# A change to a kernel

A Trainium2 kernel in raw Bass. Each change is traced through the code before it is run; then its result is given, and at the end why.

## The inputs

From the reference program:

~~~python
kernel_name = 'mk_adj_ffn_d1_adj_r2_51ba83'
~~~

The reference program's inputs, by name, type and shape:

~~~text
x: float32 [10000, 128]
adj: float32 [10000, 10000]
L0_gnn_item_feat: float32 [10000, 128]
L0_gnn_W_item: float32 [128, 128]
L0_gnn_b_item: float32 [128]
L0_gnn_W_user: float32 [128, 128]
L0_gnn_b_user: float32 [128]
L0_ffn_gate_w: float32 [128, 8]
L0_ffn_gate_b: float32 [8]
L0_ffn_W1: float32 [8, 128, 256]
L0_ffn_b1: float32 [8, 256]
L0_ffn_W2: float32 [8, 256, 128]
L0_ffn_b2: float32 [8, 128]
~~~

## The kernel

This version passes the check below. Parts that the changes do not touch are left out, as marked.

~~~python
import concourse.bass as bass
from concourse import mybir
from contextlib import ExitStack
import numpy as np
P = 128
N = 10000
D = 128
E = 8
H = 256
HH = H // P
T = 500
NB = N // T
Q = 4
TQ = T // Q
KT = N // P
KREM = N - KT * P
CT = 2
NC = KT // CT
NPOS = NC + 1
RAW = 8
SPL = 4
GT = 3
GD = GT * D
NG = KT // GT
NPAIR = NG // 2
ISLOTS = 5
HBANKS = 4
# ... lines 28 to 33 stand in the diff
    return min(NG + 1, 2 * p // GT + HBANKS) if p >= 0 else 0
def groups_at(p):
    return range(groups_by(p - 1), groups_by(p))
# ... lines 37 to 54 stand in the diff
    ACT = mybir.ActivationFunctionType
    AX = mybir.AxisListType
    with ExitStack() as ctx:
        def sb(name, shape, dt=fp32):
            return ctx.enter_context(nc.sbuf_tensor(name, shape, dt))
        def bank(name):
            return ctx.enter_context(nc.psum_tensor(name, [P, 512], fp32))
# ... lines 62 to 73 stand in the diff
        gate_b_sb = sb("gate_b_sb", [P, Q * E])
# ... lines 75 to 93 stand in the diff
        xr_sb = sb("xr_sb", [P, Q * D])
        xt_sb = sb("xt_sb", [P, Q * D])
        stats_sb = [sb(f"stats_sb{n}", [TQ, Q * 6]) for n in range(2)]
# ... lines 97 to 103 left out
        sum_sb = sb("sum_sb", [TQ, Q])
        inv_sb = sb("inv_sb", [TQ, Q])
# ... lines 106 to 142 stand in the diff
        lo_ready = sem("lo_ready")
        adj_used = sem("adj_used")
# ... lines 145 to 152 left out
        u_kept = sem("u_kept")
        u_dense = sem("u_dense")
# ... lines 155 to 161 stand in the diff
        t_var = sem("t_var")
        t_rstd = sem("t_rstd")
        t_normed = sem("t_normed")
        t_back = sem("t_back")
        xn_hi_ready = sem("xn_hi_ready")
        xn_ready = sem("xn_ready")
        xn_lo_ready = sem("xn_lo_ready")
        logits_done = sem("logits_done")
        gate_step = sem("gate_step")
        shift_ready = sem("shift_ready")
        exp_ready = sem("exp_ready")
# ... lines 173 to 189 stand in the diff
            return ap.bitcast(fp32)
# ... lines 191 to 210 stand in the diff
                if c >= ISLOTS:
                    sp.wait_ge(h_product, 2 * (c - ISLOTS) + 2)
# ... lines 213 to 230 stand in the diff
                sp.dma_start(x_sb[:, :], xT[i]).then_inc(x_landed, 16)
            for p in range(NPOS):
# ... lines 233 to 235 left out
                    load_items(p // 3 + 2)
                load_step(0, p)
# ... lines 238 to 244 stand in the diff
                        sp.wait_ge(u_turned, i)
                        load_xr(i)
# ... lines 247 to 258 stand in the diff
            def user(i):
                pool.wait_ge(u_var, i + 1)
                nc.gpsimd.tensor_tensor(rstd_sb[0][:, :], var_sb[0][:, :], power_sb[:, :], ALU.pow).then_inc(u_rstd, 1)
            def tail(i):
                pool.wait_ge(t_var, i)
# ... lines 264 to 281 stand in the diff
            def h_hi_group(g):
                if g < NG:
# ... lines 284 to 296 stand in the diff
                n, odd = divmod(p - W_SPLIT, 2)
                if p >= W_SPLIT and odd == 0 and n < len(weight_parts):
                    hi, _, landed = weight_parts[n]
                    if n < len(w1_pieces):
                        act.wait_ge(const_landed, N_CONST)
                    else:
                        act.wait_ge(w2_landed[n - len(w1_pieces)], 16)
                    nc.scalar.activation(hi, landed, ACT.Copy).then_inc(w_hi_ready, 1)
            def user(i, p):
                if p == A_USER:
                    act.wait_ge(u_turned, i + 1)
                    nc.scalar.activation(xn_sb[:, :], ps_x[:, 0:T], ACT.Copy).then_inc(u_kept, 1)
            def tail(i, p):
# ... lines 310 to 359 stand in the diff
                    split_hi(i, p)
                    if not with_tail:
                        for g in groups_split_at(p):
                            h_hi_group(g)
                        weights(p)
                    if with_tail:
                        tail(i, p)
                    if with_finish:
                        experts(i - 1, p + NPOS)
                        if p == A_STORE:
                            finish(i)
                    if with_tail:
# ... lines 372 to 378 stand in the diff
            for p in range(NPOS):
                tail(NB, p)
# ... lines 381 to 386 left out
            finish(NB + 1)
            act.wait_ge(stored, 16 * NB)
# ... lines 389 to 407 stand in the diff
                                        ALU.subtract).then_inc(h_ready, 1)
            def h_lo_group(g):
# ... lines 410 to 434 stand in the diff
                last.then_inc(stats_done, 1)
                dve.wait_ge(stats_done, count)
                nc.vector.memset(var_sb[n][:, :], 0.0).then_inc(var_clear, 1)
                for q in range(Q):
                    last = nc.vector.bn_aggr(mv_sb[n][:, q * 2:(q + 1) * 2], stats_sb[n][:, q * 6:(q + 1) * 6])
                last.then_inc(moments_done, 1)
                dve.wait_ge(moments_done, count)
                nc.vector.tensor_scalar(var_sb[n][:, :], quarters(mv_sb[n][:, :], 2)[:, :, 1], EPS, None,
                                        ALU.add).then_inc(var_done, 1)
            def normalise(n, out, rows, done):
                for q in range(Q):
                    last = nc.vector.tensor_scalar(out[:, q * D:(q + 1) * D], rows[:, q * D:(q + 1) * D],
                                                   mv_sb[n][:, 2 * q:2 * q + 1], rstd_sb[n][:, q:q + 1],
                                                   ALU.subtract, ALU.mult)
                last.then_inc(done, 1)
            def user(i, p):
                if p == V_USTATS:
                    dve.wait_ge(xr_landed, i * 16 + 16)
                    moments(0, xr_sb[0:TQ, :], u_stats, u_moments, u_var, i + 1)
                if p == V_UNORM:
                    dve.wait_ge(u_rstd, i + 1)
                    normalise(0, xr_sb[0:TQ, :], xr_sb[0:TQ, :], u_normed)
            def tail(i, p):
# ... lines 458 to 475 stand in the diff
                prob = quarters(prob_sb[:, :], E)
                if p == V_LOGITS:
                    dve.wait_ge(logits_done, i)
                    nc.vector.tensor_tensor(logit_sb[:, :], ps_g[0:TQ, 0:Q * E], gate_b_sb[0:TQ, :], ALU.add).then_inc(gate_step, 1)
# ... lines 480 to 482 left out
                    nc.vector.tensor_tensor(quarters(shift_sb[:, :], E), by_e, top_sb[:, :].unsqueeze(2).to_broadcast([TQ, Q, E]),
                                            ALU.subtract).then_inc(shift_ready, 1)
# ... lines 485 to 501 left out
                if p == V_RANK:
                    dve.wait_ge(gate_step, step + 7)
                    nc.vector.tensor_tensor(quarters(eq_sb, E * E), quarters(eq_sb, E * E),
                                            before_sb[0:TQ, :].unsqueeze(1).to_broadcast([TQ, Q, E * E]),
                                            ALU.mult).then_inc(gate_step, 1)
                    dve.wait_ge(gate_step, step + 8)
                    nc.vector.tensor_tensor(gt_sb, gt_sb, eq_sb, ALU.add).then_inc(gate_step, 1)
                if p == V_WEIGHT:
                    dve.wait_ge(gate_step, step + 9)
                    nc.vector.tensor_reduce(rank_sb[:, :], gt_sb.rearrange("p (c f) -> p c f", f=E),
                                            AX.X, ALU.add).then_inc(rank_ready, 1)
# ... lines 513 to 545 stand in the diff
                    if not with_tail:
                        for g in groups_split_at(p):
                            h_lo_group(g)
                        weights(p)
                    if with_tail:
# ... lines 551 to 558 stand in the diff
            one_pass(0, False, False)
            one_pass(1, True, False)
            with dve.Fori(2, NB) as i:
                one_pass(i, True, True)
# ... lines 563 to 574 stand in the diff
            def h_group(g):
                b, c, half = g % HBANKS, g // 2, g % 2
                tiles = GT if g < NG else 1
                if half == 0:
                    pe.wait_ge(item_landed[c % ISLOTS], 16 * (c // ISLOTS + 1))
                if g >= HBANKS:
                    pe.wait_ge(h_ready, g - HBANKS + 1)
                for k in range(tiles):
                    at = half * GD + k * P
# ... lines 584 to 591 stand in the diff
                    h_group(g)
                pe.wait_ge(h_ready, min((CT * p + CT - 1) // GT, NG) + 1 if p < NC else NG + 1)
# ... lines 594 to 601 stand in the diff
                    m_hi = a_hi[q][:, c * T:(c + 1) * T]
# ... lines 603 to 609 stand in the diff
                    last = nc.tensor.transpose(ps_x[:, q * TQ:(q + 1) * TQ], rows[0:TQ, q * D:(q + 1) * D],
                                               ident_sb[0:TQ, 0:TQ])
                last.then_inc(done, 1)
# ... lines 613 to 635 stand in the diff
                    pe.wait_ge(x1_ready, i)
                    for q in range(Q):
                        last = nc.tensor.transpose(ps_v[0:TQ, q * D:(q + 1) * D], x1_sb[:, q * TQ:(q + 1) * TQ],
                                                   ident_sb[:, :])
                    last.then_inc(t_turned, 1)
                if p == T_BACK:
                    pe.wait_ge(t_normed, i)
# ... lines 643 to 649 left out
                if p == T_TRANS:
                    pe.wait_ge(cw_ready, i)
                    for q in range(Q):
                        last = nc.tensor.transpose(ps_g[0:E, q * TQ:(q + 1) * TQ], cw_sb[:, q * E:(q + 1) * E],
                                                   ident_sb[0:TQ, 0:TQ])
                    last.then_inc(cwT_done, 1)
            def experts(i, p):
                if p in STARTS:
                    e = STARTS.index(p)
# ... lines 659 to 687 stand in the diff
                        pe.wait_ge(relu_ready, i)
                    if not with_tail:
                        h_for(p)
                    if not with_tail and p == U_DENSE:
                        pe.wait_ge(const_landed, N_CONST)
                    adj_step(i, p)
                    if with_tail:
                        tail(i, p)
                    if with_finish:
                        experts(i - 1, p + NPOS)
                    if with_tail:
# ... lines 699 to 705 stand in the diff
            for p in range(NPOS):
                tail(NB, p)
# ... lines 708 to 711 left out
def kernel(x, adj, L0_gnn_item_feat, L0_gnn_W_item, L0_gnn_b_item, L0_gnn_W_user, L0_gnn_b_user, L0_ffn_gate_w,
# ... lines 713 to 717 left out
    x, adj, item, w_item, b_item, w_user, b_user, gate_w, gate_b, w1, b1, w2, b2 = (
        _np.asarray(a) for a in (x, adj, L0_gnn_item_feat, L0_gnn_W_item, L0_gnn_b_item, L0_gnn_W_user, L0_gnn_b_user,
# ... lines 720 to 739 stand in the diff
        "b_user": b_user.reshape(D, 1),
        "gate_w": gate_w,
        "gate_b_rows": _np.broadcast_to(_np.tile(gate_b, Q), (P, Q * E)),
# ... lines 743 to 752 stand in the diff
    args = [nc.dram_tensor(name, a.shape, _mybir.dt.from_np(a.dtype), kind="ExternalInput").ap()
            for name, a in arrays.items()]
# ... lines 755 to 758 left out
~~~

## The check

Each version is built for the chip and then run in the instruction-level simulator with its race detector on. The run must end, and the outputs must be finite and agree with the reference within bounds. A version can fail by a data race, a semaphore race, a deadlock, NaN or inf, wrong values, a read of memory that it has not written, or a refusal by the build. The simulator fills memory that was never written with NaN and refuses most reads of bytes that still belong to an earlier tile. The race detector takes semaphore waits and drains, with what follows from them, as order. Queue order serves between TensorE's matmuls and transposes, except in the row-tile case below; on another engine it does not order a compute instruction's write after an earlier compute instruction's read, whatever the distance. It also counts as data races, when nothing orders them, two engines on one PSUM bank and 32-partition quadrant, reads included; two matmuls from different row tiles of one tiling mode into one bank and quadrant; and two Pool instructions in which different Q7 cores both read or both write the same 16 partitions, the cores being counted from each operand's start partition. A wait on an engine's compute instruction covers its earlier compute instructions. Most reads of SBUF or PSUM bytes last written under another tensor's name are refused, padding included.

## Change 1, to the kernel above

~~~diff
--- before.py
+++ after.py
@@ -28,6 +28,8 @@
 EPS = 1e-5
 LO_ROW = 32
 GS = 9
+LO_REST = 2 * LO_ROW
+REST = LO_REST + KREM
 assert NC * CT == KT and NG * GT == KT and NPAIR * 2 == NG
 assert NPOS % RAW == 0 and NPOS % SPL == 0
 def groups_by(p):
@@ -37,18 +39,24 @@
 HLAG = 3
 def groups_split_at(p):
     return groups_at(0) if p == 0 else groups_at(p - HLAG) if p > HLAG else ()
-T_TURN, T_BACK, T_GATE, T_TRANS = 2, 10, 13, 23
+T_TURN, T_BACK, T_GATE, T_TRANS = 2, 9, 13, 23
 U_TURN, U_DENSE = 35, 38
-STARTS = (27, 31, 35, 39, 44, 49, 54, 59)
-NSPLIT = 6
-DOWN = [8 if e < NSPLIT else 6 for e in range(E)]
+STARTS = tuple(range(14, 14 + 5 * E, 5))
+DOWNS = tuple(p + 8 for p in STARTS)
+SCALES = (32, 34, 37, 40, 45, 50, 55, 60)
+ADDS = tuple(p + 1 for p in SCALES)
+SPREADS = 4
+S_SPREAD = (34, 34, 34, 35, 40, 45, 49, 54)
 W_SPLIT = 16
-AHEAD = 2
-A_RELU, A_TOKEN, A_NORM, A_EXP, A_SPLIT, A_SPREAD, A_STORE, A_KEEP, A_USER, A_FFN, A_SCALED = 2, 5, 12, 17, 25, 26, 31, 37, 38, 4, 6
-V_X1, V_STATS, V_NORM, V_LO, V_FINISH, V_USTATS, V_UNORM, V_FFN, V_SCALED = 2, 7, 9, 25, 29, 12, 34, 4, 7
-V_LOGITS, V_PROB, V_COMPARE, V_RANK, V_WEIGHT, V_SPREAD = 16, 18, 20, 21, 22, 26
+A_RELU, A_NORM, A_XN, A_EXP, A_SPREAD, A_SEND, A_STORE, A_USER, A_FFN, A_SCALED = 2, 11, 12, 17, 26, 27, 30, 38, 4, 6
+V_X1, V_STATS, V_NORM, V_LO, V_USTATS, V_UNORM, V_SCALED = 2, 5, 8, 12, 13, 34, 7
+V_LOGITS, V_PROB, V_COMPARE, V_RANK, V_WEIGHT = 16, 18, 20, 21, 22
+P_TAIL, P_USER = 6, 14
+def since(engine, semaphore, count):
+    if not isinstance(count, int) or count > 0:
+        engine.wait_ge(semaphore, count)
 def build(nc, adj_main, adj_rem, xT, xR, itemT, item_rem, w_itemT, b_item, w_userT, b_user, gate_w,
-          gate_b_rows, w1, b1, w2, b2, ident, before, pick, outT):
+          gate_b_rows, w1, b1, w2, b2, ident, before, outT):
     fp32 = mybir.dt.float32
     fp32r = mybir.dt.float32r
     ALU = mybir.AluOpType
@@ -62,12 +70,11 @@
         def sem(name):
             return ctx.enter_context(nc.semaphore(name))
         h_hi = sb("h_hi", [P, (KT + 1) * D], fp32r)
-        h_lo = sb("h_lo", [P, (KT + 1) * D], fp32r)
+        h_lo = sb("h_lo", [P, KT * D], fp32r)
         with ExitStack() as whole:
             raw = [whole.enter_context(nc.sbuf_tensor(f"raw{s}", [P, CT * T], fp32)) for s in range(RAW)]
         a_lo = [sb(f"a_lo{s}", [P, CT * T], fp32r) for s in range(RAW)]
         a_hi = [sb(f"a_hi{s}", [P, CT * T], fp32r) for s in range(SPL)]
-        w_item_sb = sb("w_item_sb", [P, D])
         w_user_sb = sb("w_user_sb", [P, D])
         b_user_sb = sb("b_user_sb", [P, 1])
         gate_w_sb = sb("gate_w_sb", [P, E])
@@ -75,19 +82,16 @@
         w1_hi = sb("w1_hi", [P, E * H], fp32r)
         w1_lo = sb("w1_lo", [P, E * H], fp32r)
         b1_sb = sb("b1_sb", [P, E * HH])
-        w2_hi = sb("w2_hi", [P, NSPLIT * HH * D], fp32r)
-        w2_lo = sb("w2_lo", [P, NSPLIT * HH * D], fp32r)
-        w2_sb = sb("w2_sb", [P, (E - NSPLIT) * HH * D])
-        b2_hi = sb("b2_hi", [P, D], fp32r)
-        b2_lo = sb("b2_lo", [P, D], fp32r)
+        w2_hi = sb("w2_hi", [P, E * HH * D], fp32r)
+        w2_lo = sb("w2_lo", [P, E * HH * D], fp32r)
+        b2_sb = sb("b2_sb", [P, E])
         ident_sb = sb("ident_sb", [P, P])
         before_sb = sb("before_sb", [P, E * E])
-        pick_sb = sb("pick_sb", [P, E * P], fp32r)
         power_sb = sb("power_sb", [TQ, Q])
         x_sb = sb("x_sb", [P, T])
         r_sb = sb("r_sb", [P, T])
         x1_sb = sb("x1_sb", [P, T])
-        x1_kept = sb("x1_kept", [P, T])
+        o_sb = sb("o_sb", [P, T])
         xn_sb = sb("xn_sb", [P, T])
         xn_hi = sb("xn_hi", [P, T], fp32r)
         xn_lo = sb("xn_lo", [P, T], fp32r)
@@ -106,37 +110,41 @@
         prob_sb = sb("prob_sb", [TQ, Q * E])
         rank_sb = sb("rank_sb", [TQ, Q * E])
         cw_sb = sb("cw_sb", [TQ, Q * E])
-        cw_parts = sb("cw_parts", [P, T], fp32r)
-        g_sb = [sb(f"g_sb{j}", [P, T]) for j in range(HH)]
+        cwT_sb = sb("cwT_sb", [E, T])
+        with ExitStack() as whole:
+            g_sb = [[whole.enter_context(nc.sbuf_tensor(f"g_sb{s}_{j}", [P, T], fp32)) for j in range(HH)] for s in range(2)]
+        g_lo = [[sb(f"g_lo{s}_{j}", [P, T], fp32r) for j in range(HH)] for s in range(2)]
         with ExitStack() as first_pass:
             items = [first_pass.enter_context(nc.sbuf_tensor(f"items{s}", [P, 2 * GD], fp32)) for s in range(ISLOTS)]
-        gs_hi = [[sb(f"gs_hi{s}_{j}", [P, T], fp32r) for j in range(HH)] for s in range(2)]
-        gs_sb = [sb(f"gs_sb{j}", [P, T]) for j in range(HH)]
-        gs_lo = [sb(f"gs_lo{j}", [P, T], fp32r) for j in range(HH)]
-        o_sb = r_sb
+            w_item_sb = first_pass.enter_context(nc.sbuf_tensor("w_item_sb", [P, D], fp32))
+            ones_sb = first_pass.enter_context(nc.sbuf_tensor("ones_sb", [P, P], fp32r))
+            bias_rows = first_pass.enter_context(nc.sbuf_tensor("bias_rows", [P, GD], fp32r))
+        g_hi = [[sb(f"g_hi{s}_{j}", [P, T], fp32r) for j in range(HH)] for s in range(2)]
+        spread_sb = [sb(f"spread_sb{s}", [P, T]) for s in range(SPREADS)]
+        t_sb = [sb(f"t_sb{s}", [P, T]) for s in range(2)]
+        scales = nc.dram_tensor("scales", (E, T), fp32).ap()
         gt_sb = xt_sb[0:TQ, 0:Q * E * E]
         eq_sb = xt_sb[0:TQ, Q * E * E:2 * Q * E * E]
         acc = bank("acc")
         ps_x = bank("ps_x")
         ps_v = bank("ps_v")
         ps_g = bank("ps_g")
-        ps_w = bank("ps_w")
         ps_z = [bank(f"ps_z{j}") for j in range(HH)]
-        ps_y = bank("ps_y")
-        ps_h = [ps_v, ps_g, ps_w, ps_z[0]]
+        ps_y = [bank(f"ps_y{s}") for s in range(2)]
+        ps_h = [ps_v, ps_g, ps_y[0], ps_z[0]]
         w_item_landed = sem("w_item_landed")
         b_item_landed = sem("b_item_landed")
-        pick_landed = [sem(f"pick_landed{n}") for n in range(2)]
         const_landed = sem("const_landed")
         item_landed = [sem(f"item_landed{s}") for s in range(ISLOTS)]
         bias_hi_ready = sem("bias_hi_ready")
+        rest_ready = sem("rest_ready")
         bias_ready = sem("bias_ready")
         h_product = sem("h_product")
         h_hi_ready = sem("h_hi_ready")
         h_ready = sem("h_ready")
         w_hi_ready = sem("w_hi_ready")
         w_ready = sem("w_ready")
-        w2_landed = [sem(f"w2_landed{n}") for n in range(-(-NSPLIT * HH * D // T))]
+        w2_landed = [sem(f"w2_landed{n}") for n in range(-(-E * HH * D // T))]
         power_ready = sem("power_ready")
         raw_landed = [sem(f"raw_landed{s}") for s in range(RAW)]
         hi_ready = sem("hi_ready")
@@ -155,7 +163,6 @@
         relu_ready = sem("relu_ready")
         x1_ready = sem("x1_ready")
         t_turned = sem("t_turned")
-        xt_ready = sem("xt_ready")
         t_stats = sem("t_stats")
         t_moments = sem("t_moments")
         var_clear = sem("var_clear")
@@ -173,17 +180,16 @@
         rank_ready = sem("rank_ready")
         cw_ready = sem("cw_ready")
         cwT_done = sem("cwT_done")
-        cw_hi_ready = sem("cw_hi_ready")
-        parts_ready = sem("parts_ready")
+        cwT_ready = sem("cwT_ready")
+        cw_stored = sem("cw_stored")
+        spread_landed = [sem(f"spread_landed{s}") for s in range(SPREADS)]
         z_done = sem("z_done")
-        spread_done = sem("spread_done")
         gelu_ready = sem("gelu_ready")
-        gs_ready = sem("gs_ready")
-        gs_hi_ready = sem("gs_hi_ready")
-        gs_lo_ready = sem("gs_lo_ready")
+        g_hi_ready = sem("g_hi_ready")
+        g_lo_ready = sem("g_lo_ready")
         down_done = sem("down_done")
-        kept_ready = sem("kept_ready")
-        out_ready = sem("out_ready")
+        scaled = sem("scaled")
+        added = sem("added")
         stored = sem("stored")
         block = ctx.enter_context(nc.Block())
         def val(ap):
@@ -191,20 +197,20 @@
         def quarters(ap, width):
             return ap.rearrange("p (q c) -> p q c", c=width)
         b_item_raw = xn_sb
-        b2_raw = xt_sb
-        landing = [g_sb[0], g_sb[1], r_sb, x1_sb, x1_kept]
+        landing = [g_sb[0][0], g_sb[0][1], r_sb, x1_sb, o_sb]
+        def expert(i, e):
+            return i * E + (e - E)
         def pieces(width):
             return [(landing[n], at, min(T, width - at)) for n, at in enumerate(range(0, width, T))]
         w1_pieces = pieces(E * H)
-        w2_pieces = pieces(NSPLIT * HH * D)
+        w2_pieces = pieces(E * HH * D)
         weight_parts = [(hi[:, at:at + width], lo[:, at:at + width], landed[:, 0:width])
                         for hi, lo, parts in ((w1_hi, w1_lo, w1_pieces), (w2_hi, w2_lo, w2_pieces))
                         for landed, at, width in parts]
-        pick_parts = [(slice(0, E * P // 2), raw[RAW - 1][:, 0:E * P // 2]), (slice(E * P // 2, E * P), xr_sb[:, 0:E * P // 2])]
         consts = [(ident_sb, ident), (w_user_sb, w_userT), (b_user_sb, b_user), (gate_w_sb, gate_w),
-                  (gate_b_sb, gate_b_rows), (b1_sb, b1), (w2_sb, w2[:, NSPLIT * HH * D:]),
+                  (gate_b_sb, gate_b_rows), (b1_sb, b1), (b2_sb, b2),
                   (before_sb, before)]
-        N_CONST = 16 * (len(consts) + 1 + len(w1_pieces))
+        N_CONST = 16 * (len(consts) + len(w1_pieces))
         @block.sync
         def _(sp):
             def load_items(c):
@@ -213,18 +219,14 @@
                 if c < NPAIR:
                     sp.dma_start(items[c % ISLOTS][:, :], itemT[c]).then_inc(item_landed[c % ISLOTS], 16)
                 else:
-                    sp.dma_start(items[c % ISLOTS][:, 0:KREM], item_rem).then_inc(item_landed[c % ISLOTS], 16)
+                    sp.dma_start(items[c % ISLOTS][:, 0:P], item_rem).then_inc(item_landed[c % ISLOTS], 16)
             def load_step(i, p):
                 s = p % RAW
-                if isinstance(i, int) and i == 0 and p < RAW:
-                    if s == RAW - 1:
-                        sp.wait_ge(bias_ready, 3)
-                else:
-                    sp.wait_ge(adj_used, i * NPOS + (p - RAW + 1))
+                since(sp, adj_used, i * NPOS + (p - RAW + 1))
                 if p < NC:
                     sp.dma_start(raw[s][:, :], adj_main[i, p]).then_inc(raw_landed[s], 16)
                 else:
-                    sp.dma_start(raw[s][0:KREM, 0:T], adj_rem[i]).then_inc(raw_landed[s], 16)
+                    sp.dma_start(raw[s][0:REST, 0:T], adj_rem[i]).then_inc(raw_landed[s], 16)
             def load_xr(i):
                 sp.dma_start(xr_sb[0:TQ, :], xR[i]).then_inc(xr_landed, 16)
             def load_x(i):
@@ -238,7 +240,16 @@
                 if p == RAW:
                     load_xr(0)
                     load_x(0)
-            with sp.Fori(1, NB) as i:
+            def spread(i, p):
+                for e in range(E):
+                    if p != S_SPREAD[e]:
+                        continue
+                    if e == 0:
+                        sp.wait_ge(cw_stored, i * 16)
+                    since(sp, scaled, expert(i, e) - (SPREADS - 1))
+                    sp.dma_start(spread_sb[e % SPREADS][:, :],
+                                 scales[e].partition_broadcast(P)).then_inc(spread_landed[e % SPREADS], 16)
+            def one_pass(i, with_finish):
                 for p in range(NPOS):
                     load_step(i, p)
                     if p == 2:
@@ -247,12 +258,22 @@
                     if p == RAW:
                         sp.wait_ge(x1_ready, i)
                         load_x(i)
+                    if with_finish:
+                        spread(i - 1, p + NPOS)
+                    spread(i, p)
+            one_pass(1, False)
+            with sp.Fori(2, NB) as i:
+                one_pass(i, True)
+            for p in range(NPOS):
+                spread(NB - 1, p + NPOS)
+                spread(NB, p)
+            for p in range(NPOS, 2 * NPOS):
+                spread(NB, p)
         @block.gpsimd
         def _(pool):
             nc.gpsimd.memset(power_sb[:, :], -0.5).then_inc(power_ready, 1)
             for dst, src in consts:
                 pool.dma_start(dst[:, :], src).then_inc(const_landed, 16)
-            pool.dma_start(b2_raw[:, 0:D], b2).then_inc(const_landed, 16)
             for landed, at, width in w1_pieces:
                 pool.dma_start(landed[:, 0:width], w1[:, at:at + width]).then_inc(const_landed, 16)
             pool.wait_ge(power_ready, 1)
@@ -264,18 +285,43 @@
                 nc.gpsimd.tensor_tensor(rstd_sb[1][:, :], var_sb[1][:, :], power_sb[:, :], ALU.pow).then_inc(t_rstd, 1)
             user(0)
             for n, (landed, at, width) in enumerate(w2_pieces):
-                pool.wait_ge(w_ready, 2 + n + 1)
+                pool.wait_ge(w_ready, n + 1)
                 pool.dma_start(landed[:, 0:width], w2[:, at:at + width]).then_inc(w2_landed[n], 16)
-            with pool.Fori(1, NB) as i:
-                tail(i)
-                user(i)
-            tail(NB)
+            def add(i, p):
+                for e in range(E):
+                    if p != ADDS[e]:
+                        continue
+                    pool.wait_ge(scaled, expert(i, e) + 1)
+                    if e == 0:
+                        since(pool, stored, i * 16 - 16)
+                        pool.wait_ge(x1_ready, i)
+                    else:
+                        pool.wait_ge(added, expert(i, e))
+                    nc.gpsimd.tensor_tensor(o_sb[:, :], x1_sb[:, :] if e == 0 else o_sb[:, :], t_sb[e % 2][:, :],
+                                            ALU.add).then_inc(added, 1)
+            def one_pass(i, with_finish):
+                for p in range(NPOS):
+                    if p == P_TAIL:
+                        tail(i)
+                    if p == P_USER:
+                        user(i)
+                    if with_finish:
+                        add(i - 1, p + NPOS)
+                    add(i, p)
+            one_pass(1, False)
+            with pool.Fori(2, NB) as i:
+                one_pass(i, True)
+            for p in range(NPOS):
+                if p == P_TAIL:
+                    tail(NB)
+                add(NB - 1, p + NPOS)
+                add(NB, p)
+            for p in range(NPOS, 2 * NPOS):
+                add(NB, p)
         @block.scalar
         def _(act):
             act.dma_start(b_item_raw[0:1, 0:D], b_item).then_inc(b_item_landed, 16)
             act.dma_start(w_item_sb[:, :], w_itemT).then_inc(w_item_landed, 16)
-            for n, (cols, landed) in enumerate(pick_parts):
-                act.dma_start(landed, pick[:, cols]).then_inc(pick_landed[n], 16)
             def h_hi_part(b, at, rows, cols, product):
                 act.wait_ge(h_product, product)
                 nc.scalar.activation(h_hi[0:rows, at], ps_h[b][0:rows, 0:cols], ACT.Copy).then_inc(h_hi_ready, 1)
@@ -284,13 +330,13 @@
                     h_hi_part(g % HBANKS, slice(g * GD, (g + 1) * GD), P, GD, g + 1)
                 else:
                     act.wait_ge(bias_hi_ready, 1)
-                    h_hi_part(g % HBANKS, slice(KT * D, (KT + 1) * D), KREM, D, g + 1)
+                    h_hi_part(g % HBANKS, slice(KT * D, (KT + 1) * D), REST, D, g + 1)
             def split_hi(i, p):
                 s, q = p % RAW, p % SPL
                 act.wait_ge(raw_landed[s], i * (16 * (NPOS // RAW)) + 16 * (p // RAW + 1))
                 if not (isinstance(i, int) and i == 0 and p < SPL):
                     act.wait_ge(adj_used, i * NPOS + (p - SPL + 1))
-                rows, cols = (P, CT * T) if p < NC else (KREM, T)
+                rows, cols = (P, CT * T) if p < NC else (REST, T)
                 nc.scalar.activation(a_hi[q][0:rows, 0:cols], raw[s][0:rows, 0:cols],
                                      ACT.Copy).then_inc(hi_ready, 1)
             def weights(p):
@@ -310,50 +356,38 @@
                 if p == A_RELU:
                     act.wait_ge(adj_used, i * NPOS)
                     nc.scalar.activation(r_sb[:, :], acc[:, 0:T], ACT.Relu, bias=b_user_sb[:, 0:1]).then_inc(relu_ready, 1)
-                if p == A_TOKEN:
-                    act.wait_ge(t_turned, i)
-                    nc.scalar.activation(xt_sb[0:TQ, :], ps_v[0:TQ, :], ACT.Copy).then_inc(xt_ready, 1)
                 if p == A_NORM:
                     act.wait_ge(t_back, i)
+                    since(act, z_done, (i - 1) * (E * HH))
+                    nc.scalar.activation(xn_hi[:, :], ps_x[:, 0:T], ACT.Copy).then_inc(xn_hi_ready, 1)
+                if p == A_XN:
                     nc.scalar.activation(xn_sb[:, :], ps_x[:, 0:T], ACT.Copy).then_inc(xn_ready, 1)
-                if p == A_SPLIT:
-                    act.wait_ge(xn_ready, i)
-                    if not (isinstance(i, int) and i == 1):
-                        act.wait_ge(z_done, i * (E * HH) - E * HH)
-                    nc.scalar.activation(xn_hi[:, :], xn_sb[:, :], ACT.Copy).then_inc(xn_hi_ready, 1)
                 if p == A_EXP:
                     act.wait_ge(shift_ready, i)
                     nc.scalar.activation(exp_sb[:, :], shift_sb[:, :], ACT.Exp).then_inc(exp_ready, 1)
-                if p == A_KEEP:
-                    if not (isinstance(i, int) and i == 1):
-                        act.wait_ge(out_ready, i - 1)
-                        act.wait_ge(stored, i * 16 - 16)
-                    act.wait_ge(x1_ready, i)
-                    nc.scalar.activation(x1_kept[:, :], x1_sb[:, :], ACT.Copy).then_inc(kept_ready, 1)
                 if p == A_SPREAD:
                     act.wait_ge(cwT_done, i)
-                    nc.scalar.activation(cw_parts[0:E, :], ps_g[0:E, 0:T], ACT.Copy).then_inc(cw_hi_ready, 1)
+                    since(act, cw_stored, i * 16 - 16)
+                    nc.scalar.activation(cwT_sb[:, :], ps_g[0:E, 0:T], ACT.Copy).then_inc(cwT_ready, 1)
+                if p == A_SEND:
+                    act.wait_ge(cwT_ready, i)
+                    since(act, scaled, expert(i, 0))
+                    act.dma_start(scales, cwT_sb[:, :]).then_inc(cw_stored, 16)
             def experts(i, p):
                 if p - A_FFN in STARTS:
                     e = STARTS.index(p - A_FFN)
-                    if not (isinstance(i, int) and i == 1 and e == 0):
-                        if 0 < e <= NSPLIT:
-                            act.wait_ge(gs_lo_ready, i * (NSPLIT * HH) + HH * (e - NSPLIT))
-                        else:
-                            act.wait_ge(gs_ready, i * (E * HH) + HH * (e - E))
+                    since(act, down_done, expert(i, e) - 1)
                     for j in range(HH):
                         act.wait_ge(z_done, i * (E * HH) + (HH * (e - E) + j + 1))
-                        nc.scalar.activation(g_sb[j][:, :], ps_z[j][:, 0:T], ACT.Gelu,
+                        nc.scalar.activation(g_sb[e % 2][j][:, :], ps_z[j][:, 0:T], ACT.Gelu,
                                              bias=b1_sb[:, e * HH + j:e * HH + j + 1]).then_inc(gelu_ready, 1)
-                if p - A_SCALED in STARTS[:NSPLIT]:
+                if p - A_SCALED in STARTS:
                     e = STARTS.index(p - A_SCALED)
-                    if not (isinstance(i, int) and i == 1 and e < 2):
-                        act.wait_ge(down_done, i * E + (e - E - 1))
                     for j in range(HH):
-                        act.wait_ge(gs_ready, i * (E * HH) + (HH * (e - E) + j + 1))
-                        nc.scalar.activation(gs_hi[e % 2][j][:, :], g_sb[j][:, :], ACT.Copy).then_inc(gs_hi_ready, 1)
+                        act.wait_ge(gelu_ready, i * (E * HH) + (HH * (e - E) + j + 1))
+                        nc.scalar.activation(g_hi[e % 2][j][:, :], g_sb[e % 2][j][:, :], ACT.Copy).then_inc(g_hi_ready, 1)
             def finish(i):
-                act.wait_ge(out_ready, i - 1)
+                act.wait_ge(added, expert(i, 0))
                 act.dma_start(outT[i - 2], o_sb[:, :]).then_inc(stored, 16)
             def one_pass(i, with_tail, with_finish):
                 for p in range(NPOS):
@@ -372,7 +406,7 @@
                         experts(i, p)
                     user(i, p)
             one_pass(0, False, False)
-            act.wait_ge(w_ready, len(weight_parts) + 2)
+            act.wait_ge(w_ready, len(weight_parts))
             one_pass(1, True, False)
             with act.Fori(2, NB) as i:
                 one_pass(i, True, True)
@@ -389,19 +423,18 @@
         @block.vector
         def _(dve):
             nc.vector.memset(val(h_hi[:, KT * D:]), 0.0)
-            nc.vector.memset(val(h_lo[:, KT * D:]), 0.0)
-            nc.vector.memset(val(cw_parts[:, :]), 0.0).then_inc(bias_hi_ready, 1)
+            nc.vector.memset(val(bias_rows[:, :]), 0.0)
+            nc.vector.memset(val(ones_sb[:, :]), 0.0).then_inc(bias_hi_ready, 1)
+            dve.wait_ge(bias_hi_ready, 1)
+            nc.vector.memset(val(ones_sb[0:1, :]), 1.0)
+            nc.vector.memset(val(ones_sb[LO_ROW:LO_ROW + 1, :]), 1.0)
             dve.wait_ge(b_item_landed, 16)
-            dve.wait_ge(bias_hi_ready, 1)
             bias = b_item_raw[0:1, 0:D].unsqueeze(1).to_broadcast([1, GT, D])
-            row_hi = quarters(cw_parts[0:1, 0:GD], D)
+            row_hi = quarters(bias_rows[0:1, 0:GD], D)
             nc.vector.tensor_copy(row_hi, bias).then_inc(bias_hi_ready, 1)
             dve.wait_ge(bias_hi_ready, 2)
-            nc.vector.tensor_tensor(quarters(cw_parts[LO_ROW:LO_ROW + 1, 0:GD], D), bias, val(row_hi),
+            nc.vector.tensor_tensor(quarters(bias_rows[LO_ROW:LO_ROW + 1, 0:GD], D), bias, val(row_hi),
                                     ALU.subtract).then_inc(bias_ready, 1)
-            for n, (cols, landed) in enumerate(pick_parts):
-                dve.wait_ge(pick_landed[n], 16)
-                nc.vector.tensor_copy(pick_sb[:, cols], landed).then_inc(bias_ready, 1)
             def h_lo_part(b, at, rows, cols, ready):
                 dve.wait_ge(h_hi_ready, ready)
                 nc.vector.tensor_tensor(h_lo[0:rows, at], ps_h[b][0:rows, 0:cols], val(h_hi[0:rows, at]),
@@ -410,25 +443,25 @@
                 if g < NG:
                     h_lo_part(g % HBANKS, slice(g * GD, (g + 1) * GD), P, GD, g + 1)
                 else:
-                    h_lo_part(g % HBANKS, slice(KT * D, (KT + 1) * D), KREM, D, g + 1)
+                    dve.wait_ge(h_hi_ready, g + 1)
+                    rest = h_hi[LO_REST:REST, KT * D:(KT + 1) * D]
+                    nc.vector.tensor_tensor(rest, ps_h[g % HBANKS][LO_REST:REST, 0:D], val(rest),
+                                            ALU.subtract).then_inc(h_ready, 1)
             def split_lo(i, p):
                 s, q = p % RAW, p % SPL
                 dve.wait_ge(hi_ready, i * NPOS + (p + 1))
-                rows, cols = (P, CT * T) if p < NC else (KREM, T)
-                nc.vector.tensor_tensor(a_lo[s][0:rows, 0:cols], raw[s][0:rows, 0:cols],
-                                        val(a_hi[q][0:rows, 0:cols]), ALU.subtract).then_inc(lo_ready, 1)
+                whole, high = raw[s][:, :], a_hi[q][:, :]
+                low = a_lo[s][:, :]
+                if p == NC:
+                    whole, high = (t[LO_ROW:LO_ROW + KREM, 0:T] for t in (raw[s], a_hi[q]))
+                    low = high
+                nc.vector.tensor_tensor(low, whole, val(high), ALU.subtract).then_inc(lo_ready, 1)
             def weights(p):
                 n, odd = divmod(p - W_SPLIT, 2)
                 if p >= W_SPLIT and odd == 1 and n < len(weight_parts):
                     hi, lo, landed = weight_parts[n]
                     dve.wait_ge(w_hi_ready, n + 1)
                     nc.vector.tensor_tensor(lo, landed, val(hi), ALU.subtract).then_inc(w_ready, 1)
-                if p == W_SPLIT:
-                    dve.wait_ge(const_landed, N_CONST)
-                    nc.vector.tensor_copy(b2_hi[:, :], b2_raw[:, 0:D]).then_inc(w_ready, 1)
-                    dve.wait_ge(w_ready, 1)
-                    nc.vector.tensor_tensor(b2_lo[:, :], b2_raw[:, 0:D], val(b2_hi[:, :]),
-                                            ALU.subtract).then_inc(w_ready, 1)
             def moments(n, rows, stats_done, moments_done, var_done, count):
                 for q in range(Q):
                     last = nc.vector.bn_stats(stats_sb[n][:, q * 6:(q + 1) * 6], rows[:, q * D:(q + 1) * D])
@@ -458,18 +491,17 @@
                 if p == V_X1:
                     dve.wait_ge(relu_ready, i)
                     dve.wait_ge(x_landed, i * 16)
-                    if not (isinstance(i, int) and i == 1):
-                        dve.wait_ge(kept_ready, i - 1)
+                    since(dve, added, expert(i, 0) - (E - 1))
                     nc.vector.tensor_tensor(x1_sb[:, :], x_sb[:, :], r_sb[:, :], ALU.add).then_inc(x1_ready, 1)
                 if p == V_STATS:
-                    dve.wait_ge(xt_ready, i)
-                    moments(1, xt_sb[0:TQ, :], t_stats, t_moments, t_var, i)
+                    dve.wait_ge(t_turned, i)
+                    moments(1, ps_v[0:TQ, :], t_stats, t_moments, t_var, i)
                 if p == V_NORM:
                     dve.wait_ge(t_rstd, i)
-                    normalise(1, xt_sb[0:TQ, :], xt_sb[0:TQ, :], t_normed)
+                    normalise(1, xt_sb[0:TQ, :], ps_v[0:TQ, :], t_normed)
                 if p == V_LO:
                     dve.wait_ge(xn_hi_ready, i)
-                    nc.vector.tensor_tensor(xn_lo[:, :], xn_sb[:, :], val(xn_hi[:, :]), ALU.subtract).then_inc(xn_lo_ready, 1)
+                    nc.vector.tensor_tensor(xn_lo[:, :], ps_x[:, 0:T], val(xn_hi[:, :]), ALU.subtract).then_inc(xn_lo_ready, 1)
                 step = i * GS - GS
                 by_e = quarters(logit_sb[:, :], E)
                 exp_by_e = quarters(exp_sb[:, :], E)
@@ -513,33 +545,22 @@
                     dve.wait_ge(rank_ready, i)
                     nc.vector.scalar_tensor_tensor(out=cw_sb[:, :], in0=rank_sb[:, :], scalar=1.5, in1=prob_sb[:, :],
                                                    op0=ALU.is_lt, op1=ALU.mult).then_inc(cw_ready, 1)
-                if p == V_SPREAD:
-                    dve.wait_ge(cw_hi_ready, i)
-                    nc.vector.tensor_tensor(cw_parts[LO_ROW:LO_ROW + E, :], ps_g[0:E, 0:T], val(cw_parts[0:E, :]),
-                                            ALU.subtract).then_inc(parts_ready, 1)
             def experts(i, p):
-                if p - V_FFN in STARTS:
-                    e = STARTS.index(p - V_FFN)
-                    dve.wait_ge(spread_done, i * E + (e + 1 - E))
-                    if e > NSPLIT:
-                        dve.wait_ge(down_done, i * E + (e - E))
+                if p - V_SCALED in STARTS:
+                    e = STARTS.index(p - V_SCALED)
                     for j in range(HH):
-                        dve.wait_ge(gelu_ready, i * (E * HH) + (HH * (e - E) + j + 1))
-                        scaled = g_sb[j] if e < NSPLIT else gs_sb[j]
-                        nc.vector.tensor_tensor(scaled[:, :], ps_w[:, 0:T], g_sb[j][:, :],
-                                                ALU.mult).then_inc(gs_ready, 1)
-                if p - V_SCALED in STARTS[:NSPLIT]:
-                    e = STARTS.index(p - V_SCALED)
-                    if not (isinstance(i, int) and i == 1 and e == 0):
-                        dve.wait_ge(down_done, i * E + (e - E))
-                    for j in range(HH):
-                        dve.wait_ge(gs_hi_ready, i * (NSPLIT * HH) + (HH * (e - NSPLIT) + j + 1))
-                        nc.vector.tensor_tensor(gs_lo[j][:, :], g_sb[j][:, :], val(gs_hi[e % 2][j][:, :]),
-                                                ALU.subtract).then_inc(gs_lo_ready, 1)
-            def finish(i):
-                dve.wait_ge(down_done, i * E - E)
-                dve.wait_ge(kept_ready, i - 1)
-                nc.vector.tensor_tensor(o_sb[:, :], ps_y[:, 0:T], x1_kept[:, :], ALU.add).then_inc(out_ready, 1)
+                        dve.wait_ge(g_hi_ready, i * (E * HH) + (HH * (e - E) + j + 1))
+                        nc.vector.tensor_tensor(g_lo[e % 2][j][:, :], g_sb[e % 2][j][:, :], val(g_hi[e % 2][j][:, :]),
+                                                ALU.subtract).then_inc(g_lo_ready, 1)
+                for e in range(E):
+                    if p != SCALES[e]:
+                        continue
+                    dve.wait_ge(down_done, expert(i, e) + 1)
+                    dve.wait_ge(spread_landed[e % SPREADS], i * (16 * E // SPREADS) + 16 * (e // SPREADS + 1 - E // SPREADS))
+                    since(dve, added, expert(i, e) - 1)
+                    nc.vector.scalar_tensor_tensor(out=t_sb[e % 2][:, :], in0=ps_y[e % 2][:, 0:T], scalar=b2_sb[:, e:e + 1],
+                                                   in1=spread_sb[e % SPREADS][:, :], op0=ALU.add,
+                                                   op1=ALU.mult).then_inc(scaled, 1)
             def one_pass(i, with_tail, with_finish):
                 for p in range(NPOS):
                     split_lo(i, p)
@@ -551,8 +572,6 @@
                         tail(i, p)
                     if with_finish:
                         experts(i - 1, p + NPOS)
-                        if p == V_FINISH:
-                            finish(i)
                     if with_tail:
                         experts(i, p)
                     user(i, p)
@@ -563,12 +582,9 @@
             for p in range(NPOS):
                 tail(NB, p)
                 experts(NB - 1, p + NPOS)
-                if p == V_FINISH:
-                    finish(NB)
                 experts(NB, p)
             for p in range(NPOS, 2 * NPOS):
                 experts(NB, p)
-            finish(NB + 1)
         @block.tensor
         def _(pe):
             pe.wait_ge(w_item_landed, 16)
@@ -584,8 +600,8 @@
                     nc.tensor.matmul(ps_h[b][:, k * D:(k + 1) * D], items[c % ISLOTS][:, at:at + P],
                                      w_item_sb[:, :], start=(k == 0), stop=False)
                 if g == 0:
-                    pe.wait_ge(bias_ready, 2)
-                nc.tensor.matmul(ps_h[b][:, 0:tiles * D], pick_sb[:, 0:P], cw_parts[:, 0:tiles * D],
+                    pe.wait_ge(bias_ready, 1)
+                nc.tensor.matmul(ps_h[b][:, 0:tiles * D], ones_sb[:, :], bias_rows[:, 0:tiles * D],
                                  start=False, stop=True).then_inc(h_product, 1)
             def h_for(p):
                 for g in groups_at(p):
@@ -594,8 +610,11 @@
             def adj_step(i, p):
                 q = p % SPL
                 pe.wait_ge(lo_ready, i * NPOS + (p + 1))
-                tiles = CT if p < NC else 1
-                for c in range(tiles):
+                if p == NC:
+                    nc.tensor.matmul(acc[:, 0:T], h_hi[:, KT * D:(KT + 1) * D], a_hi[q][:, 0:T],
+                                     start=False, stop=True).then_inc(adj_used, 1)
+                    return
+                for c in range(CT):
                     k = p * CT + c
                     w_hi = h_hi[:, k * D:(k + 1) * D]
                     w_lo = h_lo[:, k * D:(k + 1) * D]
@@ -603,7 +622,7 @@
                     m_lo = a_lo[p % RAW][:, c * T:(c + 1) * T]
                     nc.tensor.matmul(acc[:, 0:T], w_hi, m_hi, start=(k == 0), stop=False)
                     nc.tensor.matmul(acc[:, 0:T], w_hi, m_lo, start=False, stop=False)
-                    last = nc.tensor.matmul(acc[:, 0:T], w_lo, m_hi, start=False, stop=(k == KT))
+                    last = nc.tensor.matmul(acc[:, 0:T], w_lo, m_hi, start=False, stop=False)
                 last.then_inc(adj_used, 1)
             def back(rows, done):
                 for q in range(Q):
@@ -613,23 +632,22 @@
             def user(i, p):
                 if p == U_TURN:
                     pe.wait_ge(u_normed, i + 1)
+                    since(pe, xn_lo_ready, i)
+                    since(pe, xn_ready, i)
                     back(xr_sb, u_turned)
                 if p == U_DENSE:
                     pe.wait_ge(u_kept, i + 1)
                     nc.tensor.matmul(acc[:, 0:T], w_user_sb[:, :], xn_sb[:, :], start=False, stop=False).then_inc(u_dense, 1)
             def down(i, e):
+                since(pe, scaled, expert(i, e) - 1)
                 for j in range(HH):
-                    if e < NSPLIT:
-                        pe.wait_ge(gs_lo_ready, i * (NSPLIT * HH) + (HH * (e - NSPLIT) + j + 1))
-                        cols = slice((e * HH + j) * D, (e * HH + j + 1) * D)
-                        nc.tensor.matmul(ps_y[:, 0:T], w2_hi[:, cols], gs_hi[e % 2][j][:, :], start=False, stop=False)
-                        nc.tensor.matmul(ps_y[:, 0:T], w2_hi[:, cols], gs_lo[j][:, :], start=False, stop=False)
-                        last = nc.tensor.matmul(ps_y[:, 0:T], w2_lo[:, cols], gs_hi[e % 2][j][:, :], start=False, stop=False)
-                    else:
-                        pe.wait_ge(gs_ready, i * (E * HH) + (HH * (e - E) + j + 1))
-                        n = (e - NSPLIT) * HH + j
-                        last = nc.tensor.matmul(ps_y[:, 0:T], w2_sb[:, n * D:(n + 1) * D], gs_sb[j][:, :], start=False,
-                                         stop=(e == E - 1 and j == HH - 1))
+                    pe.wait_ge(g_lo_ready, i * (E * HH) + (HH * (e - E) + j + 1))
+                    cols = slice((e * HH + j) * D, (e * HH + j + 1) * D)
+                    hi, lo = g_hi[e % 2][j][:, :], g_lo[e % 2][j][:, :]
+                    y = ps_y[e % 2][:, 0:T]
+                    nc.tensor.matmul(y, w2_hi[:, cols], hi, start=(j == 0), stop=False)
+                    nc.tensor.matmul(y, w2_hi[:, cols], lo, start=False, stop=False)
+                    last = nc.tensor.matmul(y, w2_lo[:, cols], hi, start=False, stop=(j == HH - 1))
                 last.then_inc(down_done, 1)
             def tail(i, p):
                 if p == T_TURN:
@@ -659,29 +677,15 @@
                     if e == 0:
                         pe.wait_ge(xn_hi_ready, i)
                         pe.wait_ge(xn_lo_ready, i)
-                    if not (isinstance(i, int) and i == 1 and e == 0):
-                        pe.wait_ge(gelu_ready, i * (E * HH) + HH * (e - E))
                     for j in range(HH):
+                        since(pe, gelu_ready, i * (E * HH) + (HH * (e - E) + j - 1))
                         at = e * H + j * P
                         nc.tensor.matmul(ps_z[j][:, 0:T], w1_hi[:, at:at + P], xn_hi[:, :], start=True, stop=False)
                         nc.tensor.matmul(ps_z[j][:, 0:T], w1_hi[:, at:at + P], xn_lo[:, :], start=False, stop=False)
                         nc.tensor.matmul(ps_z[j][:, 0:T], w1_lo[:, at:at + P], xn_hi[:, :], start=False,
                                          stop=True).then_inc(z_done, 1)
-                    if e == 0:
-                        pe.wait_ge(parts_ready, i)
-                    if not (isinstance(i, int) and i == 1 and e == 0):
-                        pe.wait_ge(gs_ready, i * (E * HH) + HH * (e - E))
-                    nc.tensor.matmul(ps_w[:, 0:T], pick_sb[:, e * P:(e + 1) * P], cw_parts[:, :], start=True,
-                                     stop=True).then_inc(spread_done, 1)
-                for e in range(E):
-                    if p != STARTS[e] + DOWN[e]:
-                        continue
-                    if e == 0:
-                        if not (isinstance(i, int) and i == 1):
-                            pe.wait_ge(out_ready, i - 1)
-                        nc.tensor.matmul(ps_y[:, 0:T], b2_hi[:, :], cw_parts[:, :], start=True, stop=False)
-                        nc.tensor.matmul(ps_y[:, 0:T], b2_lo[:, :], cw_parts[:, :], start=False, stop=False)
-                    down(i, e)
+                if p in DOWNS:
+                    down(i, DOWNS.index(p))
             def one_pass(i, with_tail, with_finish):
                 for p in range(NPOS):
                     if p == 0 and with_tail:
@@ -699,7 +703,7 @@
                         experts(i, p)
                     user(i, p)
             one_pass(0, False, False)
-            pe.wait_ge(w_ready, len(weight_parts) + 2)
+            pe.wait_ge(w_ready, len(weight_parts))
             one_pass(1, True, False)
             with pe.Fori(2, NB) as i:
                 one_pass(i, True, True)
@@ -720,20 +724,19 @@
                                  L0_ffn_gate_w, L0_ffn_gate_b, L0_ffn_W1, L0_ffn_b1, L0_ffn_W2, L0_ffn_b2))
     eye = _np.eye(P, dtype=_np.float32)
     before = _np.tril(_np.ones((E, E), _np.float32), -1)
-    pick = _np.zeros((P, E, P), _np.float32)
-    for e in range(E):
-        pick[e, e] = pick[LO_ROW + e, e] = 1.0
-    b2_rows = _np.zeros((P, D), _np.float32)
-    b2_rows[0:E] = b2
-    b2_rows[LO_ROW:LO_ROW + E] = b2
     blocks = adj.reshape(NB, T, N)
+    adj_rem = _np.zeros((NB, REST, T), _np.float32)
+    item_rem = _np.zeros((D, P), _np.float32)
+    for at in (0, LO_ROW, LO_REST):
+        adj_rem[:, at:at + KREM] = blocks[:, :, KT * P:].transpose(0, 2, 1)
+        item_rem[:, at:at + KREM] = item[KT * P:].T
     arrays = {
         "adj_main": blocks[:, :, :KT * P].reshape(NB, T, NC, CT, P).transpose(0, 2, 4, 3, 1).reshape(NB, NC, P, CT * T),
-        "adj_rem": blocks[:, :, KT * P:].transpose(0, 2, 1),
+        "adj_rem": adj_rem,
         "xT": x.reshape(NB, T, D).transpose(0, 2, 1),
         "xR": x.reshape(NB, Q, TQ, D).transpose(0, 2, 1, 3).reshape(NB, TQ, Q * D),
         "itemT": item[:KT * P].reshape(NPAIR, 2 * GT * P, D).transpose(0, 2, 1),
-        "item_rem": item[KT * P:].T,
+        "item_rem": item_rem,
         "w_itemT": w_item.T,
         "b_item": b_item.reshape(1, D),
         "w_userT": w_user.T,
@@ -743,10 +746,9 @@
         "w1": w1.transpose(1, 0, 2).reshape(D, E * H),
         "b1": b1.reshape(E * HH, P).T,
         "w2": w2.reshape(E * HH, P, D).transpose(1, 0, 2).reshape(P, E * HH * D),
-        "b2": b2_rows,
+        "b2": b2.T,
         "ident": eye,
         "before": _np.broadcast_to(before.reshape(-1), (P, E * E)),
-        "pick": pick.reshape(P, E * P),
     }
     arrays = {f"in_{name}": _np.ascontiguousarray(a) for name, a in arrays.items()}
     nc = _bacc.Bacc("TRN2", target_bir_lowering=False, num_devices=1)
~~~

### Trace

1. The hunks in order.
   - Constants: REST = 2·32+16 = 80, new positions for tail, expert, scale, add and spread steps.
   - SBUF: `h_lo` loses a block, `w2_hi`/`w2_lo` grow to 8 experts, and `pick_sb`, `w2_sb` and `cw_parts` go. `g_lo` lies over `g_sb`. `g_hi`, `spread_sb` and `t_sb` lie over `items`, `w_item_sb`, `ones_sb` and `bias_rows`.
   - PSUM: `ps_w` goes, `ps_y` becomes two banks.
   - Semaphores: `scaled`, `added`, `cw_stored`, `spread_landed` and others.
   - sync: remainder DMA of 80 rows, `spread` DMAs from DRAM `scales`.
   - gpsimd: `add` chain into `o_sb`.
   - scalar: `xn_hi` and `xn_sb` both copied from `ps_x`, `cwT_sb` stored to DRAM, GELU per slot.
   - vector: bias rows, stacked remainder, moments from `ps_v`, `xn_lo` from `ps_x`, scale step.
   - tensor: single remainder matmul, new down projections.
   - host: stacked remainder arrays, `b2.T`.

2. Space. Bytes per partition: h 80384, raw/a_lo 32000, a_hi 16000, w1 16384, w2 16384, seven [P, T] tensors 14000, xr and xt 4096, cwT 2000, g_sb/g_lo 8000, last group 20000 (it covers the 17920 of the first-pass group). These make 209248. Printed small tensors add about 2160 (w_user 512, ident 512, before 256, gate 160, b1, b2, stats, prob, rank and cw). The left-out small ones add about 530. The sum is near 211940 against about 212,800, and 32-byte rounding adds some 500 to 600. It appears to fit, narrowly; the left-out lines and the rounding keep this from being exact. PSUM: acc, ps_x, ps_v, ps_g, two ps_z and two ps_y are 8 banks, which fits.

3. Remainder block. Does the 128-row matmul at p=39 read junk? q=3; `a_hi[3]` rows 0:80 are copied from raw, then rows 32:48 become raw−hi in place. Rows 80:128 hold finite data from p=35 under the same name, and `h_hi` is zero there from the memset. Rows 16:32 and 48:64 of `h_hi` hold bias, against zeros in `adj_rem`. Rows 64:80 of `h_hi` become the low part. The products are hi·hi, hi·lo and lo·hi. `items` columns 0:128 are all landed. Values are right.

4. Bias rows. `ones_sb` rows 0 and 32 are set after `dve.wait_ge(bias_hi_ready, 1)`, and `bias_ready` follows on the same engine. PE waits for `bias_ready` 1. The memsets of `bias_rows` are covered by the same wait. Closed.

5. Weights. Both 2048-wide matrices make 5 pieces, so `weight_parts` has 10, split at p=16..35. Pool waits `w_ready` n+1 before refilling landing n. ACT and PE wait for 10 before pass 1; `x1_sb` is then written by DVE after `relu_ready`, which carries that wait. Closed.

6. Transposed rows in `ps_v`. DVE waits `t_turned`, takes statistics, and normalises from `ps_v` into `xt_sb`. PE's next write of `ps_v` comes after its `t_normed` wait at T_BACK. `eq_sb`/`gt_sb` overwrite `xt_sb` at p≥20, after DVE's `xn_hi_ready` wait at p=12, which follows ACT's `t_back` wait. One PSUM input per VectorE instruction is legal. Closed.

7. `ps_x` now has two readers. ACT in tail, p=11: waits `t_back` ≥ i, copies `ps_x` to `xn_hi`, increments `xn_hi_ready`. ACT, p=12 (`A_XN`): `nc.scalar.activation(xn_sb[:, :], ps_x[:, 0:T], ACT.Copy).then_inc(xn_ready, 1)`, with no wait in that branch. DVE, p=12 (`V_LO`): `dve.wait_ge(xn_hi_ready, i)`, then `tensor_tensor(xn_lo, ps_x[:, 0:T], val(xn_hi), ...)`. Is the second ACT copy ordered against the DVE read by something else?

8. Test it for i=1. ACT at p=12 first runs `split_hi`, waiting for `raw_landed[4]` and `adj_used` ≥ 40+9 = 49, which is the PE step p=8. That needs DVE's `lo_ready` of p=8, well before V_LO. So ACT's copy is not held behind `xn_lo_ready`. DVE at p=12 first waits `hi_ready` ≥ 40+13 = 53, incremented by ACT's split at p=12, which precedes the A_XN copy. Then it waits `xn_hi_ready` ≥ 1, from p=11. It never waits on `xn_ready` before V_LO. Neither direction has an edge.

9. Other passes. A middle pass i=10 gives `adj_used` ≥ 409 and `hi_ready` ≥ 413, the same relation. With i=NB=20 after the loop there are no splits, so the tails follow with only `xn_hi_ready` between the engines. PE's later `since(pe, xn_lo_ready, i)` and `since(pe, xn_ready, i)` at U_TURN protect against PE overwriting the bank, but do not order the two readers.

10. Does a read beside a read matter? The Trainium skill's PSUM page says two different engines on one bank and quadrant collide, ScalarE-read with VectorE-read included, and colliding reads return wrong data. The check counts that as a data race. Both reads cover partitions 0–127 of bank `ps_x`. In the old code `xn_lo` came from `xn_sb`, so this pair is new.

11. Other new accesses. `g_sb[e%2]` is rewritten after `down_done` expert−1, so the down step of e−2 is finished. `ps_z[j]` is reused after the GELU of the previous expert. `ps_y[e%2]` is reused after `scaled` ≥ expert−1, thus e−2 scaled. `t_sb[e%2]` waits `added` expert−1. `spread_sb` slot e%4 waits for `scaled` of e−4. `spread_landed` for i=1, e=0 needs 32+16·(1−2) = 16, and e=4 needs 32, matching two loads per pass. All close.

12. `scales` in DRAM: ACT waits `cwT_ready` before the store and `scaled` ≥ 8(i−1) before overwriting. SP waits `cw_stored` 16i before reading. `o_sb` waits for `stored` before e=0, and the store waits `added`. No waiting cycle shows: starts, downs, scales and adds run in increasing position.

13. Weighing. The narrow space sum is the only possible earlier stop, and it appears to fit. The unordered ACT and DVE reads of `ps_x` occur in every pass with a tail, on all four quadrants, first in pass 1. The forecast is a data race by PSUM bank conflict between the `A_XN` copy and the `V_LO` subtraction.

Verdict before the run: it fails with a data race (chance of passing: 6 in 100).

### Result

The version failed with a data race.

~~~text
PsumBankConflict: PSUM bank conflict (core 0): DVE READ(ps_x) and the earlier Activation READ(ps_x) both use PSUM bank 1, partitions 0-31, and nothing orders them: the earlier instruction is Activation instruction #96 and engine DVE is only synchronized with Activation instructions through #95.
Prior Instruction I-1028 : ACT Activation out=[dt.float32@xn_sb_set:[[500, 128], [1, 500]]] in=[dt.float32@ps_x_set:[[512, 128], [1, 500]], 0, 1, 0] func=ActivationFunctionType.Copy  update:S[xn_ready]++1
Current Instruction I-1890 : DVE TensorTensor wait:S[xn_hi_ready]>=1 out=[dt.float32r@xn_lo_set:[[500, 128], [1, 500]]] in=[dt.float32@ps_x_set:[[512, 128], [1, 500]], dt.float32@xn_hi_set:[[500, 128], [1, 500]]] op=AluOpType.subtract  update:S[xn_lo_ready]++1
~~~

## Trying a fix

Step 7 names the pair and steps 8 to 10 carry it to the message: Activation #96 is the `A_XN` copy (`xn_ready`), while `hi_ready` and `xn_hi_ready` bring DVE only through #95. The `V_LO` subtraction must also wait for `xn_ready`; no other printed PSUM pair shows this slip.

~~~diff
--- before.py
+++ after.py
@@ -502,4 +502,5 @@
                 if p == V_LO:
                     dve.wait_ge(xn_hi_ready, i)
+                    dve.wait_ge(xn_ready, i)
                     nc.vector.tensor_tensor(xn_lo[:, :], ps_x[:, 0:T], val(xn_hi[:, :]), ALU.subtract).then_inc(xn_lo_ready, 1)
                 step = i * GS - GS
~~~

The DVE read of `ps_x` now follows both ACT copies, on all four quadrants and in every tail. No cycle appears: DVE at p=12 already waits for ACT's split at p=12, directly before the `A_XN` copy, and that copy waits for nothing of `V_LO`. Space and existing counts stay the same. The remaining risk is a second fault among the new expert, spread and scale steps, hidden until now; their printed waits close on recounting, so a pass is likely. Chance of passing: 87 in 100.

The patched version passed the check.

The run confirms that the added wait orders the two `ps_x` reads; the patched version was not run on a chip. It is a cure, giving up only that the subtraction could come before the `xn_sb` copy. DVE's `xn_hi_ready` wait and PE's `since(pe, xn_ready, i)` are now implied. The forecast's "DVE at p=12 already waits for ACT's split at p=12" fails for the tail of `NB`, which has no splits.

## Why change 1 failed

The check text decides the case: two engines on one PSUM bank and 32-partition quadrant must be ordered, reads included. Before the change the tail had one reader of `ps_x`, ACT's copy to `xn_sb`; both `xn_hi` and `xn_lo` were made from `xn_sb`.

A chip would be harmed when the reads overlap. The Trainium skill's PSUM page measured ScalarE-read with VectorE-read on one bank and quadrant as raising `PSUM_COLLISION`, mostly with wrong data.

The trace in hindsight. The forecast was right, and steps 7 to 10 decided it. Recounted: `adj_used` 40+9 = 49 and `hi_ready` 40+13 = 53 for i=1, 409 and 413 for i=10, and the SBUF parts sum to 209248.

Step 2 rested partly on left-out tensors and an estimate of the rounding. The result settles that the failing version was built. Step 12's "No waiting cycle shows" also leans on left-out tail lines. The failing run stopped too early to settle it, but the patched version keeps the expert waits and positions and completes in the simulator.

To carry over. When a change makes a second engine access a PSUM bank, for instance by reading it directly instead of an SBUF copy, look for an order between the two accesses wherever they share a 32-partition quadrant, two reads included. The order may be a direct semaphore wait or follow through other waits; edges from the writer to each reader and from each reader to the next writer do not give it.
